# A change to a kernel

A Trainium2 kernel in raw Bass. Each change is traced through the code before it is run; then its result is given, and at the end why.

## The inputs

From the reference program:

~~~python
kernel_name = 'mk_xattn_ffn_d1_seqx_r4_4fec20'
~~~

The reference program's inputs, by name, type and shape:

~~~text
x: float32 [2, 1024, 256]
ctx_1024: float32 [2, 64, 256]
mask_BxS2_bk0: bool [2, 64]
L0_xattn_ln_x_w: float32 [256]
L0_xattn_ln_x_b: float32 [256]
L0_xattn_ln_l_w: float32 [256]
L0_xattn_ln_l_b: float32 [256]
L0_xattn_Wq: float32 [256, 512]
L0_xattn_Wkv: float32 [256, 1024]
L0_xattn_q_scale: float32 [64]
L0_xattn_k_scale: float32 [64]
L0_xattn_Wo: float32 [512, 256]
L0_xattn_ln_o_w: float32 [256]
L0_xattn_ln_o_b: float32 [256]
L0_ffn_router_w: float32 [256, 16]
L0_ffn_expert_bias: float32 [16]
L0_ffn_shared_w1: float32 [1, 256, 1024]
L0_ffn_shared_w2: float32 [1, 256, 1024]
L0_ffn_shared_w3: float32 [1, 1024, 256]
L0_ffn_routed_w1: float32 [16, 256, 256]
L0_ffn_routed_w2: float32 [16, 256, 256]
L0_ffn_routed_w3: float32 [16, 256, 256]
~~~

## The kernel

This version passes the check below. Parts that the changes do not touch are left out, as marked.

~~~python
from contextlib import ExitStack
import concourse.bass as bass
from concourse import mybir
F32 = mybir.dt.float32
F32R = mybir.dt.float32r
I32 = mybir.dt.int32
ACT = mybir.ActivationFunctionType
ALU = mybir.AluOpType
AX = mybir.AxisListType
B, S, D = 2, 1024, 256
M = 64
H, DH = 8, 64
INNER = H * DH
P = 128
DK = D // P
TQ = S // P
TK = TQ + 1
NT = B * TQ
BH = B * H
QC = 512
CH = S // QC
# ... lines 22 to 24 left out
E, HID = 16, 256
# ... lines 26 to 39 left out
RING = 3
# ... lines 41 to 46 left out
PROBS = 2 * BATCH
TURNS = 5
# ... lines 49 to 58 left out
def build(nc, x, ctx, mask, ln_x_w, ln_x_b, ln_l_w, ln_l_b, wq, wkv, q_scale, k_scale, wo,
          ln_o_w, ln_o_b, router_w, expert_bias, sw1, sw2, sw3, rw1, rw2, rw3, out, dbg=None):
    es = ExitStack()
    def sb(name, shape, dt=F32, stack=es):
        return stack.enter_context(nc.sbuf_tensor(name, shape, dt))
    def sem(name):
        return es.enter_context(nc.semaphore(name))
# ... lines 66 to 73 left out
    lnw = sb("lnw", [P, 2, 2, DK])
# ... lines 75 to 78 left out
    wr = sb("wr", [P, DK, RCOL])
# ... lines 80 to 88 left out
    wqkv = sb("wqkv", [P, DK, 3 * INNER], stack=first)
    xin = sb("xin", [P, 2, D], stack=first)
    xn2 = sb("xn2", [P, 2, D], stack=first)
    xT = sb("xT", [P, 2, DK, P], stack=first)
    sq = sb("sq", [P, 2, INNER], stack=first)
# ... lines 94 to 100 left out
    xsT = sb("xsT", [P, 2, DK, P], stack=moe)
    w_slot = sb("w_slot", [P, 2, DK, 2 * HID], stack=moe)
# ... lines 103 to 111 left out
    on = sb("on", [P, TQ, B, INNER], stack=att)
    kn = sb("kn", [P, TK, B, INNER], stack=att)
    vn = sb("vn", [P, TK, B, INNER], stack=att)
    k_hi, k_lo, q_hi, q_lo = [], [], [], []
    for i in range(2):
        k_hi.append(sb(f"k_hi{i}", [P, TK * P], F32R, att))
        k_lo.append(sb(f"k_lo{i}", [P, TK * P], F32R, att))
        q_hi.append(sb(f"q_hi{i}", [P, S], F32R, att))
        q_lo.append(sb(f"q_lo{i}", [P, S], F32R, att))
# ... lines 121 to 127 left out
    zneg = sb("zneg", [P, 2, DH], stack=att)
# ... lines 129 to 131 left out
    mx = sb("mx", [P, 2, TQ, CH + 1], stack=att)
    mm = sb("mm", [P, 2, TQ], stack=att)
# ... lines 134 to 140 left out
    xfT = sb("xfT", [P, DK, NT * P], stack=ffn)
    w12r = sb("w12r", [P, E, DK, 2 * HID], stack=ffn)
# ... lines 143 to 146 left out
    w12s = sb("w12s", [P, DK, 2, SH], stack=ffn)
# ... lines 148 to 150 left out
    CST_AT = 4 * (TQ + 2 * TK) * B * INNER
    rt.enter_context(nc.sbuf_tensor("below_consts", [P, CST_AT // 4], F32))
    below_bytes = nc.sbuf_bytes_remaining
    wo_sb = sb("wo_sb", [P, INNER // P, D], stack=rt)
# ... lines 155 to 164 left out
    number = sb("number", [P, E], stack=rt)
# ... lines 166 to 170 left out
    upper = sb("upper", [P, P], stack=rt)
    allones = sb("allones", [P, P], stack=rt)
    taken = sb("taken", [P, E], stack=rt)
    tiles_i = sb("tiles_i", [P, E], I32, rt)
    tiles_f = sb("tiles_f", [P, E], stack=rt)
    ends = [sb(f"ends{k}", [P, E], stack=rt) for k in range(2)]
    offs = sb("offs", [P, E], stack=rt)
    posf = sb("posf", [P, NT], stack=rt)
    rt_bytes = below_bytes - nc.sbuf_bytes_remaining
    PER_E = 4 * DK * 2 * HID
    OVER_C = (CST_AT - W12_AT) // PER_E
    OVER_R = (CST_AT + cst_bytes - W12_AT) // PER_E
    OVER_END = -(-(CST_AT + rt_bytes - W12_AT) // PER_E)
    rt.close()
    early.close()
    score_banks = [es.enter_context(nc.psum_tensor(f"score_banks{i}", [P, 2, QC], F32)) for i in range(2)]
    bank = [score_banks[i // 2][:, i % 2, :] for i in range(4)]
# ... lines 188 to 194 stand in the diff
    first_loaded = [sem(f"first_tile_loaded{c}") for c in range(B)]
    first_var, first_rs = sem("first_var_ready"), sem("first_rs_ready")
    xnorm_ready, xt_turned, xT_ready = sem("xnorm_ready"), sem("xt_turned"), sem("xT_ready")
    first_norm = sem("first_norm_ready")
    q_made, k_made, v_made = sem("q_made"), sem("k_made"), sem("v_made")
    sq_ready, ssq_ready, nrm_ready = sem("sq_ready"), sem("ssq_ready"), sem("nrm_ready")
    q_used, k_used, v_used = sem("q_used"), sem("k_used"), sem("v_used")
    ring_made, ring_used, hi_ready = sem("ring_made"), sem("ring_used"), sem("hi_ready")
    neg_ready = sem("neg_ready")
    scores_made, probs_ready, pv_done = sem("scores_made"), sem("probs_ready"), sem("pv_done")
    summed, tail_ready, o_ready = sem("summed"), sem("tail_ready"), sem("o_ready")
    sum_kept, o_kept, sum_spread = sem("sum_kept"), sem("o_kept"), sem("sum_spread")
    ctx_copied = sem("context_values_copied")
    rec_ready, rec_stored, rec_loaded = sem("rec_ready"), sem("rec_stored"), sem("rec_loaded")
    c_loaded, xres_ready, xres_used = sem("c_loaded"), sem("xres_ready"), sem("xres_used")
    xres_loaded = [sem(f"xres_loaded{i}") for i in range(2)]
    y_made, y_used, cvar_ready, crs_ready = sem("y_made"), sem("y_used"), sem("cvar_ready"), sem("crs_ready")
# ... lines 212 to 237 left out
    K_LEFT, Q_LEFT, K_RIGHT, K_CTX, Q_RIGHT = range(TURNS)
    HALF = TQ // CH
    LEFT_MASKED = CH * TQ
    RIGHT_MASKED = LEFT_MASKED + 1
    NEG_AT = {0: 0, PHASES // 2: 1}
    OWN_TURNS = {(0, 0): (Q_RIGHT,)}
    NEXT_TURNS = {(1, 3): (K_LEFT,), (3, 0): (Q_LEFT,), (3, 3): (K_RIGHT, K_CTX)}
    OWN_ROUNDS = {0: ((), (8,), (9,), (10,)), 1: ((11,), (12,), (13,), ()), 2: ((14,), (15,), (RIGHT_MASKED,), ())}
    NEXT_ROUNDS = {3: ((), (0,), (2,), ()), 4: ((4,), (6,), (1,), (3,)), 5: ((5,), (7,), (LEFT_MASKED,), ())}
    def place_turns(i, f, a):
        after = NEXT_TURNS.get((f, a), ()) if i + 1 < PAIRS else ()
        return [(i, g) for g in OWN_TURNS.get((f, a), ())] + [(i + 1, g) for g in after]
    def place_rounds(i, f, a):
        if f in OWN_ROUNDS:
            return [(i, r) for r in OWN_ROUNDS[f][a]]
        return [(i + 1, r) for r in NEXT_ROUNDS[f][a]] if i + 1 < PAIRS else []
    def added(i):
        return ADDED if i + 1 < PAIRS else LAST_ADDED
    def probs_to(i, k):
        return 2 * (SLOTS * i + k + (k >= BOTH) + 1)
    def masked_tiles(r):
        return {LEFT_MASKED: (0, HALF), RIGHT_MASKED: (HALF, TQ)}.get(r)
    def turn_cols(g):
        if g == K_CTX:
# ... lines 262 to 277 stand in the diff
            ring_put("piece", i, r, 1)
# ... lines 279 to 288 stand in the diff
                ring_put("neg", i, NEG_AT[f])
            for a in range(len(slots) + 1):
                for j, r in place_rounds(i, f, a):
                    ring_rounds(j, (r,))
                for turn in place_turns(i, f, a):
                    ring_put("turn", *turn)
            if BOTH in WEIGHED[f]:
                ring_put("o", i)
            if f == 0 and i:
                ring_put("sums", i - 1)
            if i == PAIRS - 1 and f >= 3:
                ring_put(*(("sum", NCH - 2), ("y", 0), ("y", 1))[f - 3])
    ring_put("sum", NCH - 1)
    def ring_freed(*key):
        return sum(k[0] in ("turn", "piece", "neg") for k in ring_order[:ring_at[key] + 1])
    def made_to(u):
        return sum(k[0] not in ("o", "y") for k in ring_order[:u + 1])
    def turned_to(*turn):
        return sum(k[0] == "turn" for k in ring_order[:ring_at[("turn",) + turn] + 1])
    def ring_bank(u):
        return bank[ring_numbers[u]]
    def turned_keys(i, g):
        b = i // (PAIRS // B)
        return ring_bank(ring_at[("turn", i, g)])[:, b * M:(b + 1) * M].unsqueeze(1).to_broadcast([P, P // M, M])
    def o_bank(i, c):
        return bank[o_numbers[i + c]]
    WARM_BEFORE, WARM_MORE, WARM_BETWEEN = 11, 3, 3
    X_BANK = 0
# ... lines 317 to 323 stand in the diff
    def qk_bank(n, c, i):
        return bank[(QKV_BANK if n < NT else CTX_BANK)[c][i]]
    ln_rows = sq[0:4 * DK, 0, 0:P]
    def xT_of(n, c):
        if n < NT and c == 1:
            t = n // B
            return acc[:, t // 4, t // 2 % 2, t % 2 * D:(t % 2 + 1) * D].rearrange("p (k n) -> p k n", k=DK)
        return xT[:, c, :, :]
    def sq_of(c, i):
        return (sq, tail)[c][:, i, :]
    def late_count(t):
        return TQ + 1 + t + 1
    LOW, HIGH = slice(0, DH), slice(DH, P)
    QROWS = P // (2 * CH)
    LAST_COLS = QC // DH
    GB = NG - 1
# ... lines 340 to 364 left out
    def y_bank(t):
        if t < EARLY:
            return ring_bank(ring_at[("y", t)])
        return bank[2] if t == EARLY else bank[6]
    def turn_bank(t):
        return y_bank(t) if t < EARLY else bank[7]
    block = es.enter_context(nc.Block())
    @block.sync
    def _(sp):
        c = consts_loaded
        def load_x(t, kind):
            wait(sp, xnorm_ready, t)
            for b in range(B):
                if kind == "latent":
                    sp.dma_start(xin[:, b, :], x[b, bass.ds(t * P, P), :]).then_inc(x_loaded, 16)
                else:
                    sp.dma_start(xin[b * M:(b + 1) * M, 0, :], ctx[b, :, :]).then_inc(x_loaded, 16)
        for b in range(B):
            sp.dma_start(xin[:, b, :], x[b, 0:P, :]).then_inc(first_loaded[b], 16)
# ... lines 384 to 394 stand in the diff
                    .then_inc(c, 16)
        for r in (0, DH):
            sp.dma_start(maskrow_i[r:r + 1, :, :], mask.rearrange("(a b) m -> a b m", a=1)).then_inc(c, 16)
        sp.dma_start(ebias[:, :], expert_bias.rearrange("(a d) -> a d", a=1).to_broadcast([P, E])).then_inc(c, 16)
        sp.dma_start(wr[:, :, 0:E], router_w.rearrange("(k p) e -> p k e", p=P)).then_inc(c, 16)
        with sp.Fori(2, TQ) as t:
            load_x(t, "latent")
        load_x(TQ, "context")
        sp.wait_ge(masks_made, 1)
        for s in range(NS):
            sp.dma_start(xs_dram[s * P:(s + 1) * P, :], zrow[:, :]).then_inc(xs_zeroed, 16)
        for w, src in enumerate((sw1, sw2)):
            sp.dma_start(w12s[:, :, w, :], src[0].rearrange("(k p) h -> p k h", p=P)).then_inc(w12s_loaded, 16)
        sp.wait_ge(v_used, TQ + 1)
        for b, (own, other) in enumerate(((LOW, HIGH), (HIGH, LOW))):
            sp.dma_start(vn[other, TQ, b, :], vn[own, TQ, b, :]).then_inc(ctx_copied, 16)
# ... lines 411 to 505 left out
    def _(pool):
# ... lines 507 to 518 left out
        g.memset(zneg[:, :, :], 0.0)
# ... lines 520 to 522 left out
        def deviations(made, count, ready, twice=False):
            pool.wait_ge(made, count)
            if twice:
                g.tensor_scalar(sd[:, :, :], mv[:, :, 1:2], 1.0 + LN_EPS, LN_EPS * LN_EPS, ALU.mult, ALU.add)
# ... lines 527 to 530 left out
        for c in range(B):
            pool.wait_ge(first_var, c + 1)
            g.tensor_scalar(sd[:, c, :], mv[:, c, 1:2], 1.0 + LN_EPS, LN_EPS * LN_EPS, ALU.mult, ALU.add)
# ... lines 534 to 540 left out
        g.tensor_scalar(maskf[:, :], mask_i[:, :], -1.0, -MASKED, ALU.add, ALU.mult)
        for r in (0, DH):
            g.drain()
            g.tensor_scalar(maskrow[r:r + 1, :, :], maskrow_i[r:r + 1, :, :], -1.0, -MASKED, ALU.add, ALU.mult)
# ... lines 545 to 547 left out
        g.tensor_scalar(qks[:, 0:1], qks[:, 0:1], SCALE, None, ALU.mult)
# ... lines 549 to 576 left out
        for i in range(PAIRS - 1):
            if i:
                pool.wait_ge(ring_made, made_to(ring_at[("sums", i - 1)]))
# ... lines 580 to 596 left out
        pool.wait_ge(ring_made, made_to(ring_at[("sums", PAIRS - 2)]))
# ... lines 598 to 614 left out
        g.tensor_copy(number[:, :], number_i[:, :])
# ... lines 616 to 642 left out
    def _(pe):
# ... lines 644 to 650 left out
        nc.tensor.transpose(ring_bank(1)[:, 0:4 * DK], ln_rows, ident[0:4 * DK, 0:4 * DK]).then_inc(ln_turned, 1)
        keep_warm(WARM_MORE)
        def turn_x(t):
            if t:
                pe.wait_ge(xnorm_ready, t + 1)
            for c in range(B if t < TQ else 1):
                if t == 0:
                    pe.wait_ge((first_norm, xnorm_ready)[c], 1)
                for k in range(DK):
# ... lines 660 to 664 left out
        def project(dst, n, c, j):
            pe.wait_ge(xT_ready, n + 1)
            for k in range(DK):
                last = mm_(dst[:, :], xT_of(n, c)[:, k, :], wqkv[:, k, j * INNER:(j + 1) * INNER],
                           start=(k == 0), stop=(k == DK - 1))
            last.then_inc((q_made, k_made, v_made)[j], 1)
        def project_tile(n, c, j):
            wait(pe, *((q_used, n - 1), (k_used, n - 1), (v_used, n // B))[j])
            project(bank[QKV_BANK[c][j]], n, c, j)
        def project_late(t):
            if t:
                pe.wait_ge(v_used, max(TQ + 1, late_count(t) - len(LATE_BANKS)))
            else:
                pe.wait_ge(q_used, NT)
            project(late_bank(t), B * t + 1, 1, 2)
        turn_x(0)
        pe.wait_ge(wq_loaded, 16 * DK)
        for t in range(TQ):
# ... lines 683 to 690 stand in the diff
            turn_x(t + 1)
            project_tile(2 * t + 1, 1, 1)
        pe.wait_ge(masks_made, 1)
        def freed(*olds):
            for u in olds:
                kind = ring_order[u][0]
                if kind == "sums":
                    pe.wait_ge(sum_kept, ring_order[u][1] + 1)
                elif kind == "sum":
                    pe.wait_ge(o_ready, ring_order[u][1] + 1)
                elif kind == "o" and ring_order[u][1] == PAIRS - 1:
                    pe.wait_ge(o_ready, NCH - 1)
                elif kind == "o":
# ... lines 704 to 717 stand in the diff
            cols = slice(j * P, (j + 1) * P)
            src, first, n = {K_LEFT: (kn, 0, 4), K_RIGHT: (kn, 4, 4), K_CTX: (kn, TQ, 1),
                             Q_LEFT: (on, 0, 4), Q_RIGHT: (on, 4, 4)}[g]
            dst = ring_slot("turn", i, g)
            own = 0 if g == K_CTX else b
            for a in range(n):
                last = nc.tensor.transpose(dst[:, a * P:(a + 1) * P], src[:, first + a, own, cols], ident[:, :])
            last.then_inc(ring_made, 1)
        def piece_round(i, r):
            p, b = i % 2, i // (PAIRS // B)
            two = ring_two(i, r)
            if masked_tiles(r) is None:
                t, c = divmod(r, CH)
                if r == 0:
                    pe.wait_ge(hi_ready, max(turned_to(i, K_LEFT), turned_to(i, Q_LEFT)))
                if r == 1:
                    pe.wait_ge(hi_ready, turned_to(i, K_RIGHT))
                if t == HALF and c == 0:
                    pe.wait_ge(hi_ready, turned_to(i, Q_RIGHT))
                for h, rows in enumerate((LOW, HIGH)):
                    mm_(two[h][:, :], q_hi[p][rows, t * P:(t + 1) * P], k_hi[p][rows, c * QC:(c + 1) * QC],
                        start=True, stop=True).then_inc(ring_made, 1)
            else:
                t0, t1 = masked_tiles(r)
                pe.wait_ge(hi_ready, turned_to(i, K_CTX if t1 == HALF else Q_RIGHT))
                for h, rows in enumerate((LOW, HIGH)):
                    mm_(two[h][:, 0:(t1 - t0) * M].rearrange("p (t m) -> p t m", m=M), firstrow[rows, :],
                        maskrow[rows, b, :].unsqueeze(1).to_broadcast([DH, t1 - t0, M]),
                        start=True, stop=False, skip_group_check=True)
                for t in range(t0, t1):
                    for h, rows in enumerate((LOW, HIGH)):
                        last = mm_(two[h][:, (t - t0) * M:(t - t0 + 1) * M], q_hi[p][rows, t * P:(t + 1) * P],
                                   k_hi[p][rows, S:S + M], start=False, stop=(t == t1 - 1), skip_group_check=True)
                        if t == t1 - 1:
                            last.then_inc(ring_made, 1)
        def turn_neg(i, z):
            dst = ring_slot("neg", i, z)
            pe.wait_ge(neg_ready, 2 * i + z + 1)
            nc.tensor.transpose(dst[:, 0:P], zneg[:, :, :].rearrange("p a d -> p (a d)"), ident[:, :])\
                .then_inc(ring_made, 1)
        def score_slot(i, s):
# ... lines 759 to 762 left out
            if s == 0:
                pe.wait_ge(ring_used, ring_freed("turn", i, K_CTX))
            if s == BOTH + 1:
                pe.wait_ge(ring_used, ring_freed("turn", i, Q_RIGHT))
# ... lines 767 to 770 left out
            for lhs, rhs in ((k_hi[p], q_hi[p]), (k_hi[p], q_lo[p]), (k_lo[p], q_hi[p])):
                for h, rows in enumerate((LOW, HIGH)):
                    mm_(two[h][:, :], lhs[rows, keys], rhs[rows, queries], start=(lhs is k_hi[p] and rhs is q_hi[p]),
                        stop=False)
            if s in (0, BOTH + 1):
                pe.wait_ge(ring_used, ring_freed("neg", i, c))
# ... lines 777 to 805 left out
                    q = 2 * c + h
                    last = mm_(dst[q * QROWS:(q + 1) * QROWS, :], ones_r[:, 0:QROWS].bitcast(F32), acc[:, c, h, :],
                               start=True, stop=True)
            last.then_inc(ring_made, 1)
        def total(m):
            dst = ring_slot("sum", m)
            pe.wait_ge(summed, SUMS * (PAIRS - 1) + (LAST_LEFT_SUMMED, LAST_SUMS)[m % CH])
            for h, rows in enumerate((LOW, HIGH)):
                last = mm_(dst[rows, :], ones_r[:, 0:DH].bitcast(F32), acc[:, m % CH, h, :], start=True, stop=True)
            last.then_inc(ring_made, 1)
        pe.wait_ge(q_used, NT - 1)
        pe.wait_ge(k_used, NT - 1)
        turn_heads(0, K_LEFT)
        turn_heads(0, Q_LEFT)
        project(bank[CTX_BANK[0][1]], NT, 0, 1)
        pe.wait_ge(v_used, TQ)
# ... lines 822 to 844 stand in the diff
            if t == 0:
                pe.wait_ge(c_loaded, 48)
                pe.wait_ge(o_ready, NCH - 1)
            if t < EARLY:
                ring_slot("y", t)
            if t == TQ // 2:
                pe.wait_ge(o_ready, NCH)
            if t > EARLY:
                pe.wait_ge(y_used, t)
            if t == EARLY + 1:
                pe.wait_ge(sum_kept, PAIRS)
            for c in range(B):
                for j in range(4):
                    last = mm_(y_bank(t)[:, c * D:(c + 1) * D], on[:, t, c, j * P:(j + 1) * P], wo_sb[:, j, :],
                               start=(c == 0 and j == 0), stop=(j == 3), skip_group_check=True)
            last.then_inc(y_made, 1)
        def stage_b(i):
            more = i + 1 < PAIRS
            for f, slots in enumerate(SCORED):
# ... lines 864 to 866 left out
                for a in range(len(slots) + 1):
                    if not more and f >= PHASES // 2 and a == BATCH - 1:
                        weigh(*weighed.pop(0))
                    for one in place_rounds(i, f, a):
                        piece_round(*one)
                    for turn in place_turns(i, f, a):
                        turn_heads(*turn)
# ... lines 874 to 889 left out
        def turn_xf(t):
# ... lines 891 to 895 left out
            for c in range(B):
                for k in range(DK):
                    last = nc.tensor.transpose(turn_bank(t)[:, (c * DK + k) * P:(c * DK + k + 1) * P],
                                               xf[:, 2 * t + c, k * P:(k + 1) * P], ident[:, :])
            last.then_inc(xf_turned, 1)
        def route():
            pe.wait_ge(xf_moved, TQ)
            pe.wait_ge(y_used, TQ)
            for r in range(RR):
                for k in range(DK):
                    for i in range(RT):
                        t = RT * r + i
                        last = mm_(bank[6][i * RCOL:(i + 1) * RCOL, r * B * P:(r + 1) * B * P], wr[:, k, :],
                                   xfT[:, k, 2 * t * P:(2 * t + 2) * P], start=(k == 0), stop=(k == DK - 1),
# ... lines 910 to 927 left out
        def hidden(g, u):
# ... lines 929 to 937 left out
            for w in range(2):
                for k in range(DK):
                    last = mm_(hidden_bank(n, w)[:, :], w12s[:, k, w, u * P:(u + 1) * P],
                               xfT[:, k, bass.ds(g * GR, GR)], start=(k == 0), stop=(k == DK - 1))
            last.then_inc(hid_made, 1)
        def down(g, u, beside_pair=None):
# ... lines 944 to 950 left out
            for j in range(4):
                if j == 2 and beside_pair is not None:
# ... lines 953 to 959 left out
        def shared(n):
# ... lines 961 to 967 left out
            if now is not None and now <= EARLY:
# ... lines 969 to 974 left out
            if now is not None:
# ... lines 976 to 983 left out
        def turn_slot(s, i, c):
            pe.wait_ge(slot_loaded[c % 4], 16 * (i + c // 4 + 1))
            for k in range(DK):
# ... lines 987 to 989 left out
        def slot_hidden(s, p):
# ... lines 991 to 993 left out
            for j in range(2 * HID // P):
                for k in range(DK):
                    last = mm_(bank[2 + p][:, j * P:(j + 1) * P], w_slot[:, p, k, j * P:(j + 1) * P], xsT[:, p, k, :],
                               start=(k == 0), stop=(k == DK - 1))
# ... lines 998 to 1018 left out
    def _(act):
        a = nc.scalar.activation
        for kind, vecs in enumerate(((ln_l_w, ln_l_b), (ln_x_w, ln_x_b))):
            for i, vec in enumerate(vecs):
                r = (2 * kind + i) * DK
                act.dma_start(sq[r:r + DK, 0, 0:P], vec.rearrange("(k p) -> k p", p=P)).then_inc(ln_loaded, 16)
        act.wait_ge(small_made, 1)
        a(nrm[:, 0:2], eps[:, :, 0], ACT.Sqrt)
        def affine(n, c, kind):
            act.wait_ge(xt_turned, n + 1 if n < B or n == NT else n + B - c)
            if c == 0:
                wait(act, v_made, n // B)
            for k in range(DK):
                last = a(xT_of(n, c)[:, k, :], x_bank(n)[:, c * D + k * P:c * D + (k + 1) * P], ACT.Identity,
                         scale=lnw[:, kind, 0, k:k + 1], bias=lnw[:, kind, 1, k:k + 1])
            last.then_inc(xT_ready, 1)
        def square(n, c, i):
            wait(act, ssq_ready, n - 1)
            act.wait_ge((q_made, k_made)[i], n + 1)
            a(sq_of(c, i), qk_bank(n, c, i)[:, :], ACT.Square).then_inc(sq_ready, 1)
        def keep_v(t, c, src, count):
            act.wait_ge(v_made, count)
            a(vn[:, t, c, :], src[:, :], ACT.Copy).then_inc(v_used, 1)
        def keep_late(t):
            keep_v(t, 1, late_bank(t), late_count(t))
        def lengths(n):
            act.wait_ge(ssq_ready, n + 1)
            a(nrm[:, :], ssq[:, :], ACT.Sqrt).then_inc(nrm_ready, 1)
        act.wait_ge(ln_kept, 1)
        for c in range(B):
            affine(c, c, 0)
        for t in range(TQ):
            if t:
                lengths(2 * t - 1)
# ... lines 1053 to 1062 stand in the diff
            p = i % 2
            u = ring_at[("turn", i, g)]
            act.wait_ge(ring_made, made_to(u))
            if g in (Q_LEFT, Q_RIGHT):
                cols = turn_cols(g)
                last = a(q_hi[p][:, cols], ring_bank(u)[:, :], ACT.Copy, scale=qks[:, 0:1])
            else:
                cols = turn_cols(g)
                if g == K_CTX:
                    last = a(k_hi[p][:, cols].rearrange("p (r m) -> p r m", m=M), turned_keys(i, g), ACT.Copy,
                             scale=qks[:, 1:2])
                else:
                    last = a(k_hi[p][:, cols], ring_bank(u)[:, 0:QC], ACT.Copy, scale=qks[:, 1:2])
            last.then_inc(hi_ready, 1)
        def exponentials(i, s):
            n = SLOTS * i + s
            held = HELD * i + s - (s > BOTH)
            old = held - PROBS
            wait(act, pv_done, old + 1)
            if old >= 0:
                j, k = divmod(old, HELD)
# ... lines 1084 to 1094 left out
        def keep_sums(i):
            u = ring_at[("sums", i)]
            act.wait_ge(ring_made, made_to(u))
            wait(act, o_ready, 2 * i)
            a(rec[:, 0, :], ring_bank(u)[:, :], ACT.Copy).then_inc(sum_kept, 1)
        def keep_o(i, c):
            act.wait_ge(pv_done, HELD * i + (BOTH + 1, HELD)[c])
            wait(act, o_ready, 2 * i + c - 1)
            a(o_raw[:, c, :], o_bank(i, c)[:, :], ACT.Copy).then_inc(o_kept, 1)
        round_heads(0, K_LEFT)
        round_heads(0, Q_LEFT)
        lengths(NT - 1)
        square(NT, 0, 1)
        act.wait_ge(v_made, TQ + 1)
        for b, rows in enumerate((LOW, HIGH)):
            last = a(vn[rows, TQ, b, :], bank[CTX_BANK[0][2]][rows, :], ACT.Copy)
        last.then_inc(v_used, 1)
        lengths(NT)
        round_heads(0, K_RIGHT)
        keep_late(0)
# ... lines 1115 to 1122 stand in the diff
            for f, slots in enumerate(SCORED):
                if f == 1 and i:
                    keep_o(i - 1, 1)
                    keep_sums(i - 1)
                if f == 4 and i + 1 < PAIRS:
                    keep_o(i, 0)
                for a_ in range(len(slots) + 1):
                    for turn in place_turns(i, f, a_):
                        round_heads(*turn)
                    if a_ < len(slots):
                        exponentials(i, slots[a_])
        for i in range(PAIRS):
            stage_b(i)
        u = ring_at[("sum", NCH - 1)]
        act.wait_ge(ring_made, made_to(u))
        act.wait_ge(o_ready, NCH - 1)
        a(rec[:, 0, :], ring_bank(u)[:, :], ACT.Copy).then_inc(sum_kept, 1)
        def copy_xfT(t):
            act.wait_ge(xf_turned, t + 1)
            src = turn_bank(t)[:, :].rearrange("p (c k n) -> p k c n", c=B, k=DK)
# ... lines 1143 to 1156 left out
        def shared(n):
# ... lines 1158 to 1163 left out
            if beside(n - 1) is not None:
# ... lines 1165 to 1167 left out
        def copy_slotT(s, p):
            act.wait_ge(slot_turned, s + 1)
            a(xsT[:, p, :, :], bank[p][:, 0:D].rearrange("p (k n) -> p k n", k=DK), ACT.Copy).then_inc(slotT_ready, 1)
# ... lines 1171 to 1193 left out
    def _(dve):
        v = nc.vector
        def variances(src, ready, tiles=B):
            for c in range(tiles):
                v.bn_stats(st[:, c, :], src(c))
            v.drain()
            for c in range(tiles):
# ... lines 1201 to 1203 left out
        def normalise(dst, src, done, tiles=B):
            for c in range(tiles):
                last = v.tensor_scalar(dst(c), src(c), mv[:, c, 0:1], rs[:, c, :], ALU.subtract, ALU.mult)
            last.then_inc(done, 1)
        def sum_squares(n, c, latent, sq_at):
            for j, i in enumerate((0, 1) if latent else (1,)):
                dve.wait_ge(sq_ready, sq_at + j + 1)
                last = v.tensor_reduce(ssq[:, i * H:(i + 1) * H], sq_of(c, i).rearrange("p (h d) -> p h d", d=DH),
                                       AX.X, ALU.add)
            last.then_inc(ssq_ready, 1)
        def divide_qk(t, n, c, latent):
# ... lines 1215 to 1219 left out
            for i, used, dst in ((0, q_used, on), (1, k_used, kn)) if latent else ((1, k_used, kn),):
                rows = dst[:, t, c, :].rearrange("p (h d) -> p h d", d=DH)
                v.tensor_tensor(rows, qk_bank(n, c, i)[:, :].rearrange("p (h d) -> p h d", d=DH),
                                rnr[:, i * H:(i + 1) * H].unsqueeze(2).to_broadcast([P, H, DH]),
                                ALU.mult).then_inc(used, 1)
# ... lines 1225 to 1232 left out
        v.tensor_copy(lnw[:, :, :, :].rearrange("p a b k -> p (a b k)"), ring_bank(1)[:, 0:4 * DK]).then_inc(ln_kept, 1)
        for c in range(B):
            dve.wait_ge(first_rs, c + 1)
            v.tensor_scalar(xn2[:, c, :], xin[:, c, :], mv[:, c, 0:1], rs[:, c, :], ALU.subtract, ALU.mult)\
                .then_inc((first_norm, xnorm_ready)[c], 1)
        for t in range(TQ):
            tiles = B if t < TQ - 1 else 1
            dve.wait_ge(x_loaded, 32 * (t + 1))
            variances(xin_, var_ready, tiles)
            if t:
                sum_squares(2 * t - 1, 1, True, 2 * (2 * t - 1))
            dve.wait_ge(rs_ready, t + 1)
            dve.wait_ge(xt_turned, 2 * t + 2)
            normalise(xn2_, xin_, xnorm_ready, tiles)
            if t:
                divide_qk(t - 1, 2 * t - 1, 1, True)
            sum_squares(2 * t, 0, True, 2 * (2 * t))
            divide_qk(t, 2 * t, 0, True)
        dve.wait_ge(masks_made, 1)
        def split_heads(i, g):
            p = i % 2
            u = ring_at[("turn", i, g)]
            dve.wait_ge(hi_ready, turned_to(i, g))
            if g in (Q_LEFT, Q_RIGHT):
                cols = turn_cols(g)
                hi, lo, scale = q_hi[p], q_lo[p], qks[:, 0:1]
            else:
                cols = turn_cols(g)
                hi, lo, scale = k_hi[p], k_lo[p], qks[:, 1:2]
            if g == K_CTX:
                last = v.scalar_tensor_tensor(lo[:, cols].rearrange("p (r m) -> p r m", m=M), turned_keys(i, g), scale,
                                              hi[:, cols].rearrange("p (r m) -> p r m", m=M), ALU.mult, ALU.subtract)
            else:
                last = v.scalar_tensor_tensor(lo[:, cols], ring_bank(u)[:, 0:QC], scale, hi[:, cols],
                                              ALU.mult, ALU.subtract)
            last.then_inc(ring_used, 1)
        def reduce_round(i, r):
            for h in range(2):
                u = ring_at[("piece", i, r, h)]
                dve.wait_ge(ring_made, made_to(u))
                if masked_tiles(r) is None:
                    t, c = divmod(r, CH)
                    v.tensor_reduce(mx[:, h, t, c:c + 1], ring_bank(u)[:, :], AX.X, ALU.max).then_inc(ring_used, 1)
                else:
                    t0, t1 = masked_tiles(r)
                    v.tensor_reduce(mx[:, h, t0:t1, CH], ring_bank(u)[:, 0:(t1 - t0) * M]
                                    .rearrange("p (t m) -> p t m", m=M), AX.X, ALU.max).then_inc(ring_used, 1)
# ... lines 1280 to 1288 stand in the diff
            dve.wait_ge(ring_made, made_to(u))
            wait(dve, scores_made, 2 * (SLOTS * i - (TK, 0)[z]))
            v.tensor_tensor(neg_max[:, z * QC:(z + 1) * QC].rearrange("p (t c) -> p t c", c=P),
                            ring_bank(u)[:, 0:P].unsqueeze(1).to_broadcast([P, HALF, P]),
                            own_tile[:, tiles].unsqueeze(2).to_broadcast([P, HALF, P]), ALU.mult).then_inc(ring_used, 1)
        def add_two(i, s, summed_to):
            n = HELD * i + s
            dve.wait_ge(probs_ready, probs_to(i, s + 1))
            wait(dve, summed, SUMS * i + summed_to)
            v.tensor_tensor(tail[:, :, :], prob[:, n % PROBS, :, :], prob[:, (n + 1) % PROBS, :, :], ALU.add)\
                .then_inc(tail_ready, 1)
        def add_both(i):
            n = HELD * i + BOTH
            dve.wait_ge(probs_ready, 2 * (SLOTS * i + BOTH + 1))
            v.tensor_tensor(tail[LOW, :, :], tail[LOW, :, :], prob[LOW, n % PROBS, :, :], ALU.add).then_inc(tail_ready, 1)
        def divide(m):
            i, c = divmod(m, CH)
            b, j = divmod(i, PAIRS // B)
            if m == NCH - 2:
                u = ring_at[("sum", m)]
# ... lines 1309 to 1321 left out
            v.tensor_tensor(on[:, 4 * c:4 * c + 4, b, j * P:(j + 1) * P], o.rearrange("p (t q) -> p t q", q=P),
                            rec[:, m % 2, :].rearrange("p (t q) -> p t q", q=P), ALU.mult).then_inc(o_ready, 1)
        def invert_sums(i):
            dve.wait_ge(sum_spread, 64 * (i + 1))
            wait(dve, rec_stored, 16 * i)
            v.reciprocal(spread_rec[:, :], spread[:, :]).then_inc(rec_ready, 1)
        def invert_last():
            dve.wait_ge(sum_spread, 64 * (PAIRS - 1) + 32)
            dve.wait_ge(rec_stored, 16 * (PAIRS - 1))
            v.reciprocal(spread_rec[:, 0:LAST_COLS], spread[:, 0:LAST_COLS]).then_inc(rec_ready, 1)
        def add_left():
            v.drain()
            dve.wait_ge(summed, SUMS * (PAIRS - 1) + LAST_LEFT_SUMMED - 1)
            v.tensor_tensor(acc[:, 0, :, :], acc[:, 0, :, :], tail[:, :, :], ALU.add).then_inc(summed, 1)
        def add_right(s, rows=slice(0, P)):
            n = HELD * (PAIRS - 1) + s
            v.drain()
            dve.wait_ge(probs_ready, probs_to(PAIRS - 1, s))
            dve.wait_ge(summed, SUMS * (PAIRS - 1) + LAST_ADDED[s] - 1)
            v.tensor_tensor(acc[rows, 1, :, :], acc[rows, 1, :, :], prob[rows, n % PROBS, :, :], ALU.add).then_inc(summed, 1)
        sum_squares(NT - 1, 1, True, 2 * (NT - 1))
# ... lines 1343 to 1358 stand in the diff
        negate(0)
        def stage_b(i):
            more = i + 1 < PAIRS
            for f, slots in enumerate(SCORED):
                if f in NEG_AT:
                    keep_neg(i, NEG_AT[f])
                for a in range(len(slots) + 1):
                    if f == 1 and a == BATCH and i:
                        invert_sums(i - 1)
                    if f == 3 and a == BATCH:
                        v.drain()
                        add_both(i)
                        if not more:
                            add_left()
                        if i:
                            divide(2 * i - 2)
                    for one in place_rounds(i, f, a):
                        reduce_round(*one)
                    for turn in place_turns(i, f, a):
                        split_heads(*turn)
                if f == 2:
                    negate(1)
# ... lines 1381 to 1391 left out
                if f == 5 and more:
                    negate(0)
# ... lines 1394 to 1398 left out
        def product(g, u):
            n = SU * g + u
            dve.wait_ge(sil_ready, n + 1)
            v.tensor_tensor(hbuf[:, n % 4, :], hbuf[:, n % 4, :], hidden_bank(n, 1)[:, :], ALU.mult).then_inc(hid_ready, 1)
# ... lines 1403 to 1412 left out
        def stage_c(t, meanwhile=()):
# ... lines 1414 to 1417 left out
            for c in range(B):
                last = v.scalar_tensor_tensor(yn[:, c, :], y(c), mv[:, c, 0:1], lno[:, 0, :], ALU.subtract, ALU.mult)
# ... lines 1420 to 1425 left out
            for c in range(B):
                last = v.scalar_tensor_tensor(x2[:, 2 * t + c, :], yn[:, c, :], rs[:, c, :], xres[:, t % 2, c, :],
                                              ALU.mult, ALU.add)
# ... lines 1429 to 1444 left out
        def shared_product():
            nonlocal hid
# ... lines 1447 to 1450 left out
        while beside(hid) is not None:
# ... lines 1452 to 1463 left out
        for k in range(TOP):
            v.tensor_reduce(best[:, :], sel[:, :, :], AX.X, ALU.max)
# ... lines 1466 to 1468 left out
            v.tensor_tensor(work[0][:, :, :], work[0][:, :, :], over_tiles(number[:, :]), ALU.mult)
            v.drain()
            shared_product()
            v.tensor_reduce(best[:, :], work[0][:, :, :], AX.X, ALU.min)
            v.drain()
            v.tensor_tensor(onehot[k][:, :, :], over_tiles(number[:, :]), over_experts(best[:, :]), ALU.is_equal)
            v.drain()
            if k < TOP - 1:
                v.scalar_tensor_tensor(sel[:, :, :], onehot[k][:, :, :], MASKED, sel[:, :, :], ALU.mult, ALU.add)
# ... lines 1478 to 1480 left out
        v.tensor_reduce(taken[:, :], work[0][:, :, :].rearrange("p n e -> p e n"), AX.X, ALU.add).then_inc(taken_ready, 1)
# ... lines 1482 to 1490 left out
        before = work[src]
# ... lines 1492 to 1513 left out
        v.tensor_scalar(offs[:, :], offs[:, :], float(P), None, ALU.mult)
# ... lines 1515 to 1519 left out
        for k in range(TOP):
            v.tensor_tensor(sel[:, :, :], onehot[k][:, :, :], before[:, :, :], ALU.mult)
            v.drain()
            v.tensor_reduce(posf[:, :], sel[:, :, :], AX.X, ALU.add)
# ... lines 1524 to 1531 left out
        v.tensor_reduce(passed_sum[:, :], passed[:, :, :], AX.X, ALU.add)
# ... lines 1533 to 1538 left out
        for k in range(TOP):
            v.tensor_tensor(work[0][:, :, :], onehot[k][:, :, :], score[:, :, :], ALU.mult)
            v.drain()
            v.tensor_reduce(gate[:, :, k], work[0][:, :, :], AX.X, ALU.add)
# ... lines 1543 to 1549 left out
        def slot_product(s, p):
            dve.wait_ge(rsil_ready, s + 1)
            wait(dve, ry_made, s - 1)
            v.tensor_tensor(rgT[:, p, :], hbuf[:, p, 0:HID], bank[2 + p][:, HID:], ALU.mult).then_inc(rg_ready, 1)
# ... lines 1554 to 1562 left out
        def combine(n):
            dve.wait_ge(gathered[n % NGAT], 32 * (n // NGAT + 1))
            for k in range(TOP):
                last = v.scalar_tensor_tensor(x2[:, n, :], gat[n % NGAT][:, k, :], gate[:, n, k:k + 1], x2[:, n, :],
                                              ALU.mult, ALU.add)
# ... lines 1568 to 1587 left out
def kernel(**inputs):
# ... lines 1589 to 1593 left out
    for name in _INS:
# ... lines 1595 to 1598 left out
        args.append(nc.dram_tensor(f"in_{name}", a.shape, mybir.dt.from_np(a.dtype), kind="ExternalInput").ap())
# ... lines 1600 to 1603 left out
~~~

## The check

Each version is built for the chip and then run in the instruction-level simulator with its race detector on. The run must end, and the outputs must be finite and agree with the reference within bounds. A version can fail by a data race, a semaphore race, a deadlock, NaN or inf, wrong values, a read of memory that it has not written, or a refusal by the build. The simulator fills memory that was never written with NaN and refuses most reads of bytes that still belong to an earlier tile.

## Change 1, to the kernel above

~~~diff
--- before.py
+++ after.py
@@ -188,7 +188,8 @@
     bank += [es.enter_context(nc.psum_tensor(f"bank{i}", [P, QC], F32)) for i in range(4, 8)]
     ident_made, small_made = sem("ident_made"), sem("small_constants_made")
     ln_loaded, ln_turned, ln_kept = sem("ln_weights_loaded"), sem("ln_weights_turned"), sem("ln_weights_kept")
-    wq_loaded, wkv_loaded = sem("query_weights_loaded"), sem("key_value_weights_loaded")
+    wq_loaded, wk_loaded, wv_loaded = (sem("query_weights_loaded"), sem("key_weights_loaded"),
+                                       sem("value_weights_loaded"))
     consts_loaded, consts_made, masks_made = sem("consts_loaded"), sem("consts_made"), sem("masks_made")
     xs_zeroed = sem("xs_zeroed")
     x_loaded, var_ready, rs_ready = sem("x_loaded"), sem("var_ready"), sem("rs_ready")
@@ -262,16 +263,24 @@
             return slice(S, S + P)
         return slice(0, QC) if g in (K_LEFT, Q_LEFT) else slice(QC, S)
     ring_at, ring_order, ring_numbers = {}, [], []
-    ring_now = [4, 5, 6]
+    ring_now = [4, 5, 6, 2, 3]
+    ring_old, ring_last = [], {}
+    ring_next = 0
     o_numbers = [7]
     def ring_put(*key):
-        at = len(ring_order) % RING
+        nonlocal ring_next
+        at = ring_next % len(ring_now)
+        ring_next += 1
+        number = ring_now[at]
         ring_at[key] = len(ring_order)
+        ring_old.append(ring_last.get(number))
+        ring_last[number] = len(ring_order)
         ring_order.append(key)
-        ring_numbers.append(ring_now[at])
+        ring_numbers.append(number)
         if key[0] == "o":
-            o_numbers.append(ring_now[at])
+            o_numbers.append(number)
             ring_now[at] = o_numbers[-2]
+            ring_last[o_numbers[-2]] = ring_at[key]
     def ring_rounds(i, numbers):
         for r in numbers:
             ring_put("piece", i, r, 0)
@@ -279,10 +288,13 @@
     ring_put("turn", 0, K_LEFT)
     ring_put("turn", 0, Q_LEFT)
     ring_rounds(0, (0,))
+    ring_rounds(0, (2,))
     ring_put("turn", 0, K_RIGHT)
-    ring_rounds(0, (2, 4, 6))
+    ring_rounds(0, (4, 6, 1, 3))
     ring_put("turn", 0, K_CTX)
-    ring_rounds(0, (1, 3, 5, 7, LEFT_MASKED))
+    ring_rounds(0, (5, 7, LEFT_MASKED))
+    ring_now = ring_now[:RING]
+    ring_next = 0
     for i in range(PAIRS):
         for f, slots in enumerate(SCORED):
             if f in NEG_AT:
@@ -317,7 +329,7 @@
     def x_bank(n):
         return bank[5] if n == 1 else bank[X_BANK]
     QKV_BANK = ((2, 3, 7), (1, 6))
-    CTX_BANK = ((None, 3, 7),)
+    CTX_BANK = ((None, X_BANK, 7),)
     LATE_BANKS = (1, 7, 0)
     def late_bank(t):
         return bank[LATE_BANKS[t % len(LATE_BANKS)]]
@@ -384,11 +396,13 @@
         for k in range(DK):
             sp.dma_start(wqkv[:, k, 0:INNER], wq[k * P:(k + 1) * P, :]).then_inc(wq_loaded, 16)
         for k in range(DK):
-            sp.dma_start(wqkv[:, k, INNER:], wkv[k * P:(k + 1) * P, :]).then_inc(wkv_loaded, 16)
+            sp.dma_start(wqkv[:, k, INNER:2 * INNER], wkv[k * P:(k + 1) * P, 0:INNER]).then_inc(wk_loaded, 16)
+        load_x(1, "latent")
+        for k in range(DK):
+            sp.dma_start(wqkv[:, k, 2 * INNER:], wkv[k * P:(k + 1) * P, INNER:]).then_inc(wv_loaded, 16)
         for r in range(2):
             sp.dma_start(qks[r * DH:(r + 1) * DH, 0:1], q_scale.rearrange("(p a) -> p a", a=1)).then_inc(c, 16)
             sp.dma_start(qks[r * DH:(r + 1) * DH, 1:2], k_scale.rearrange("(p a) -> p a", a=1)).then_inc(c, 16)
-        load_x(1, "latent")
         for b in range(B):
             for r in range(P // M):
                 sp.dma_start(mask_i[r * M:(r + 1) * M, b:b + 1], mask[b, :].rearrange("(m a) -> m a", a=1))\
@@ -683,8 +697,10 @@
             project_tile(2 * t, 0, 0)
             if t == 0:
                 project_tile(2 * t + 1, 1, 0)
-                pe.wait_ge(wkv_loaded, 16 * DK)
+                pe.wait_ge(wk_loaded, 16 * DK)
             project_tile(2 * t, 0, 1)
+            if t == 0:
+                pe.wait_ge(wv_loaded, 16 * DK)
             project_tile(2 * t, 0, 2)
             if t:
                 project_tile(2 * t + 1, 1, 0)
@@ -704,14 +720,14 @@
                     pe.wait_ge(o_kept, 2 * ring_order[u][1] + 1)
             used = [u for u in olds if ring_order[u][0] in ("turn", "piece", "neg")]
             if used:
-                pe.wait_ge(ring_used, ring_freed(*ring_order[used[-1]]))
+                pe.wait_ge(ring_used, ring_freed(*ring_order[max(used)]))
         def ring_slot(*key):
             u = ring_at[key]
-            freed(*range(max(u - RING, 0), u - RING + 1))
+            freed(*[old for old in ring_old[u:u + 1] if old is not None])
             return ring_bank(u)
         def ring_two(i, r):
             u = ring_at[("piece", i, r, 0)]
-            freed(*range(max(u - RING, 0), u - RING + 2))
+            freed(*[old for old in ring_old[u:u + 2] if old is not None])
             return ring_bank(u), ring_bank(u + 1)
         def turn_heads(i, g):
             b, j = divmod(i, PAIRS // B)
@@ -822,23 +838,23 @@
         project(bank[CTX_BANK[0][2]], NT, 0, 2)
         pe.wait_ge(k_used, NT)
         piece_round(0, 0)
+        piece_round(0, 2)
         turn_heads(0, K_RIGHT)
         project_late(0)
-        piece_round(0, 2)
         project_late(1)
         piece_round(0, 4)
-        project_late(2)
         piece_round(0, 6)
         pe.wait_ge(k_used, NT + 1)
-        turn_heads(0, K_CTX)
+        project_late(2)
         project_late(3)
         piece_round(0, 1)
+        piece_round(0, 3)
+        turn_heads(0, K_CTX)
         project_late(4)
-        piece_round(0, 3)
         project_late(5)
         piece_round(0, 5)
+        piece_round(0, 7)
         project_late(6)
-        piece_round(0, 7)
         piece_round(0, LEFT_MASKED)
         project_late(7)
         def project_o(t):
@@ -1053,10 +1069,14 @@
             square(2 * t, 0, 0)
             square(2 * t, 0, 1)
             keep_v(t, 0, bank[QKV_BANK[0][2]], t + 1)
+            if t == 0:
+                affine(2, 0, 0)
+                affine(3, 1, 0)
             lengths(2 * t)
             square(2 * t + 1, 1, 0)
             for c in range(B if t < TQ - 1 else 1):
-                affine(2 * t + 2 + c, c, 1 if t == TQ - 1 else 0)
+                if t:
+                    affine(2 * t + 2 + c, c, 1 if t == TQ - 1 else 0)
             square(2 * t + 1, 1, 1)
         act.wait_ge(masks_made, 1)
         def round_heads(i, g):
@@ -1115,8 +1135,8 @@
         a(spread_rec[:, 0:1], zero[:, :], ACT.Exp)
         keep_late(1)
         keep_late(2)
+        keep_late(3)
         round_heads(0, K_CTX)
-        keep_late(3)
         for t in range(4, TQ):
             keep_late(t)
         def stage_b(i):
@@ -1280,9 +1300,7 @@
         def negate(z):
             tiles = slice(z * HALF, (z + 1) * HALF)
             v.drain()
-            v.tensor_reduce(mm[:, :, tiles], mx[:, :, tiles, :], AX.X, ALU.max)
-            v.drain()
-            v.tensor_scalar(zneg[:, :, tiles], mm[:, :, tiles], -1.0, None, ALU.mult).then_inc(neg_ready, 1)
+            v.tensor_reduce(zneg[:, :, tiles], mx[:, :, tiles, :], AX.X, ALU.max, negate=True).then_inc(neg_ready, 1)
         def keep_neg(i, z):
             u = ring_at[("neg", i, z)]
             tiles = slice(z * HALF, (z + 1) * HALF)
@@ -1343,16 +1361,16 @@
         split_heads(0, K_LEFT)
         split_heads(0, Q_LEFT)
         divide_qk(TQ - 1, NT - 1, 1, True)
+        sum_squares(NT, 0, False, 2 * NT)
         reduce_round(0, 0)
-        sum_squares(NT, 0, False, 2 * NT)
+        reduce_round(0, 2)
+        split_heads(0, K_RIGHT)
         divide_qk(TQ, NT, 0, False)
-        split_heads(0, K_RIGHT)
-        reduce_round(0, 2)
         reduce_round(0, 4)
         reduce_round(0, 6)
-        split_heads(0, K_CTX)
         reduce_round(0, 1)
         reduce_round(0, 3)
+        split_heads(0, K_CTX)
         reduce_round(0, 5)
         reduce_round(0, 7)
         reduce_round(0, LEFT_MASKED)
~~~

### Trace

1. The hunks in order.
 - Semaphores: `wkv_loaded` becomes `wk_loaded` and `wv_loaded`.
 - Ring: the prologue rotates over banks 4,5,6,2,3. `ring_old` and `ring_last` track predecessors. Round 2 moves ahead of K_RIGHT and rounds 1 and 3 ahead of K_CTX, then the ring goes back to three banks with `ring_next = 0`.
 - `CTX_BANK` key moves from bank 3 to bank 0.
 - SP: weights load in two parts, with `load_x(1)` between them. PE waits for each part.
 - `freed`, `ring_slot` and `ring_two` use `ring_old`.
 - PE, ACT and DVE prologue orders change. ACT runs the affine steps of tiles 2 and 3 earlier.
 - `negate` becomes one reduce into `zneg`.

2. Weights. Key columns INNER:2*INNER are read by `project_tile(0,0,1)` after `wk_loaded` 32. Value columns are read by `project_tile(0,0,2)` after `wv_loaded` 32. Later projections follow on PE. SP's `load_x(1)` waits `xnorm_ready` 1, which comes from the first tile's normalisation and needs no value weights. No cycle.

3. Early affine. `affine(2,0,0)` waits `xt_turned` 4 and `v_made` 1. PE reaches `turn_x(1)` after `project_tile(0,0,2)`, needing `xnorm_ready` 2. DVE's t=0 pass issues `normalise` before `sum_squares(0)`, so it does not need ACT's `lengths(0)`. xT half 0 is free once `v_made` is 1, and tile 3 goes into its own part of `acc`. The `xT_ready` order stays 0,1,2,3.

4. Prologue slots by hand: u0 K_LEFT 4, u1 Q_LEFT 5, u2/u3 round 0 in 6/2, u4/u5 round 2 in 3/4, u6 K_RIGHT 5, u7/u8 round 4 in 6/2, u9/u10 round 6 in 3/4, u11/u12 round 1 in 5/6, u13/u14 round 3 in 2/3, u15 K_CTX 4, u16/u17 round 5 in 5/6, u18/u19 round 7 in 2/3, u20/u21 LEFT_MASKED in 4/5. PE and DVE follow this order, so the `ring_made` and `ring_used` counts hold. Examples: u5 waits `ring_used` 1, u7/u8 wait 4, u20/u21 wait 17. `max(used)` is right because predecessors need not be ascending.

5. Are banks 2 and 3 free at round 0? Their last projections are tile 14's query and key, released by `q_used` 15 and `k_used` 15, both awaited before K_LEFT. Bank 6 held tile 15's key; `pe.wait_ge(k_used, NT)` precedes round 0. Round 7 in banks 2/3 against later scores: DVE's `negate(0)` follows all prologue reductions, and slot 0 waits for the neg release, which is a higher `ring_used` count than u19's. Scores cannot reach banks 2/3 after slot 0 too soon.

6. Context key in bank 0. `project` waits `xT_ready` 17, so ACT has read bank 0's last transpose. `project_late(2)` also uses bank 0, and now sits after `k_used` 17, the context division. Late values: `project_late(3)` needs `keep_late(0)`, and ACT's `keep_late(3)` precedes K_CTX as PE's `project_late(3)` precedes `turn_heads(0, K_CTX)`. DVE's `sum_squares(NT)` depends on `square(NT,0,1)`, which comes before ACT's K_RIGHT. The waits progress.

7. `negate`: the drain before the reduce covers `mx`. The zneg output is [P,2,4] and the count of `neg_ready` is unchanged. The Trainium skill does not say whether the builder takes `negate`; nothing printed speaks against it.

8. Does the reset alter banks in the tail, where code names fixed banks? Before, the prologue had 22 entries under `len(ring_order) % RING`, so the main part began at position 1. Now it begins at 0. The placement tables give 44 entries for pair 0 and 45 for pairs 1 to 6. This takes "o" as put at the end of phase 3; `WEIGHED` is not printed, but `keep_o(i, 0)` at f == 4 and `add_both` in f == 3 agree with it.

9. New tail. Pair 0's "o" is entry 29 at position 2, bank 6. Later ones are at 74, 119, and so on, position 2 each time, alternating 7 and 6. Before pair 7 the ring is [4,5,7] and the current o bank is 6. Pair 7 starts at 314; its 22 entries before "o" put "o" at 336, position 0: bank 4, and the slot becomes bank 6. Then `("sum", 14)` is at 337 in bank 5, `("y", 0)` in bank 7, `("y", 1)` in bank 6 and `("sum", 15)` in bank 5.

10. Old tail, every position moved by one: o(7,1) in bank 5, sum 14 in bank 6, y0 in 7, y1 in 4, sum 15 in 6. This fits the unchanged code: at `t == EARLY + 1` PE waits `sum_kept` PAIRS before using `bank[6]`, exactly the release of sum 15 from bank 6. The printed keys give EARLY = 2.

11. What does bank 6 hold now? `y_bank(1)` is bank 6, and `turn_bank(t)` for t < EARLY is `y_bank(t)`. So `turn_xf(1)` writes bank 6 and ACT's `copy_xfT(1)` reads it. `project_o(3)` also writes bank 6. Its waits are `y_used` 3 and `sum_kept` 8. `y_used` releases DVE's reads of y; it does not count the transposed copy, which is counted by `xf_moved`. Before, those transposes sat in bank 4, away from y3.

12. Can another printed line close this? If `turn_xf(1)` precedes `project_o(3)`, ACT's copy is still unordered against the new matmul unless some `xf_moved` wait lies between. If it follows, PE overwrites an unread y3 unless `turn_xf` waits for it. The driver loop and the start of `turn_xf` are left out. Nothing printed in `project_o` waits `xf_moved`. The Trainium skill's PSUM page requires keeping engines apart by bank and quadrant, and a PE write beside an ACT read of one bank collides.

13. Sum 15 in bank 5 and o(7,1) in bank 4 also swap places under the unseen shared-expert banks. No claim is made there. Within the ring, `ring_last[o_numbers[-2]] = ring_at[key]` preserves the release through `o_kept` or `o_ready`, so the ring itself stays sound.

14. Weighing. The prologue, the context bank, the weight split and the ring bookkeeping close. The remaining fault is the shifted rotation: y1 and its transpose land in bank 6, which `project_o(3)` reuses with waits made for the old occupant. The forecast is a data race on PSUM bank 6 around `copy_xfT(1)`; only an unseen `xf_moved` wait would save it.

Verdict before the run: it fails with a data race (chance of passing: 39 in 100).

### Result

The version passed the check. It also gave the right result on a Trainium2 chip.

## Why change 1 passed

A near version failed with a data race:

~~~text
PsumBankConflict: PSUM bank conflict (core 0): PE WRITE(bank7) and the earlier Activation READ(bank7) both use PSUM bank 7, partitions 0-31, and nothing orders them: the earlier instruction is Activation instruction #130 and engine PE is only synchronized with Activation instructions through #129.
Prior Instruction I-5364 : ACT Activation wait:S[pv_done]>=9 out=[dt.float32@o_raw_set:[[1024, 128], [1, 512]]] in=[dt.float32@bank7_set:[[512, 128], [1, 512]], 0, 1, 0] func=ActivationFunctionType.Copy  update:S[o_kept]++1
[cut]
~~~

From that version to this one:

~~~diff
--- before.py
+++ after.py
@@ -281,4 +281,5 @@
             o_numbers.append(number)
             ring_now[at] = o_numbers[-2]
+            ring_last[o_numbers[-2]] = ring_at[key]
     def ring_rounds(i, numbers):
         for r in numbers:
@@ -1069,8 +1070,12 @@
             square(2 * t, 0, 1)
             keep_v(t, 0, bank[QKV_BANK[0][2]], t + 1)
+            if t == 0:
+                affine(2, 0, 0)
+                affine(3, 1, 0)
             lengths(2 * t)
             square(2 * t + 1, 1, 0)
             for c in range(B if t < TQ - 1 else 1):
-                affine(2 * t + 2 + c, c, 1 if t == TQ - 1 else 0)
+                if t:
+                    affine(2 * t + 2 + c, c, 1 if t == TQ - 1 else 0)
             square(2 * t + 1, 1, 1)
         act.wait_ge(masks_made, 1)
~~~

The easiest place to break is the swap at an "o" entry. The left half of pair 0's attention output (`o_bank(0, 0)`) sits in bank 7 (`o_numbers = [7]`). When `("o", 0)` is put, its slot bank becomes the next output bank, and `ring_now[at] = o_numbers[-2]` puts bank 7 into the ring. `ring_slot` and `ring_two` now wait only on what `ring_last` recorded for that bank.

`ring_last[o_numbers[-2]] = ring_at[key]` records the "o" entry there. `freed` then meets kind "o" and emits `pe.wait_ge(o_kept, 2 * ring_order[u][1] + 1)`, which is `o_kept` 1 for pair 0. The old `u - RING` rule reached that entry by position.

The near version lacks the line. No prologue entry uses bank 7, so `ring_last.get(7)` gives None and the next PE entry in bank 7 waits for no copy. The message shows this: PE writes bank 7 against ACT I-5364, which waits `pv_done` 9, writes `o_raw` and increments `o_kept`. That is `keep_o(0, 0)`. The printed part of the message names no PE instruction; by the count it is likely the first half of round 6 of pair 1.

The rule is the message's, and the Trainium skill's PSUM page agrees: two engines must not meet in one bank and quadrant unordered. The version's own chip run was right.

The trace in hindsight. Steps 12 and 14 went wrong. The bank count in steps 8 to 11 holds on a recount: `("y", 1)` moves from bank 4 to bank 6, which `project_o(3)` reuses. But step 12 goes from "Nothing printed in `project_o` waits `xf_moved`" to a race, and step 14 adds "only an unseen `xf_moved` wait would save it". Both assume that no order exists.

"Only" is also false. An indirect order can come through the printed `pe.wait_ge(y_used, t)`, if DVE's release follows something ACT does after the copy. The printed lines decide neither case, so the place was an open question and no ground for forecasting a failure. The run reported no conflict; which line orders the pair is not printed.

Step 13 named the line that mattered, `ring_last[o_numbers[-2]] = ring_at[key]`, but did not run it for bank 7. Its "swap places" is also wrong: by steps 9 and 10, o(7,1) moves from bank 5 to bank 4 and sum 15 from bank 6 to bank 5. Step 5's remark on banks 2 and 3 also assumed that slot 0 uses other banks; the neg wait is printed after slot 0's first matmuls.

To carry over. When a rotation by position is replaced by a last-user record per bank, follow every bank that enters the rotation from outside, and check that the record names the entry whose wait releases its old contents, or that another wait already does. A bank shift alone is not a race until the order of the pair has been shown absent.
